# A change to a kernel

A Trainium2 kernel in raw Bass. Each change is traced through the code before it is run; then its result is given, and at the end why.

## The inputs

From the reference program:

~~~python
kernel_name = 'mk_flamingo_gated_d2_seqx_r8_7bd7d8'
~~~

The reference program's inputs, by name, type and shape:

~~~text
x: float32 [4, 256, 256]
ctx_2048: float32 [4, 256, 256]
g_xattn: float32 [2]
g_ffn: float32 [2]
L0_ffn_gate_w: float32 [256, 8]
L0_ffn_w1: float32 [8, 256, 128]
L0_ffn_b1: float32 [8, 128]
L0_ffn_w2: float32 [8, 128, 256]
L0_ffn_b2: float32 [8, 256]
L0_ffn_shared_w1: float32 [256, 256]
L0_ffn_shared_b1: float32 [256]
L0_ffn_shared_w2: float32 [256, 256]
L0_ffn_shared_b2: float32 [256]
L1_ffn_rw1: float32 [256, 128]
L1_ffn_rw2: float32 [128, 8]
L1_ffn_w1: float32 [8, 256, 1024]
L1_ffn_b1: float32 [8, 1024]
L1_ffn_w2: float32 [8, 1024, 256]
L1_ffn_b2: float32 [8, 256]
~~~

## The kernel

This version passes the check below. Parts that the changes do not touch are left out, as marked.

~~~python
from contextlib import ExitStack
import numpy as np
import concourse.bass as bass
from concourse import mybir
F32 = mybir.dt.float32
BF16 = mybir.dt.bfloat16
F16 = mybir.dt.float16
I32 = mybir.dt.int32
U32 = mybir.dt.uint32
ALU = mybir.AluOpType
ACT = mybir.ActivationFunctionType
AX = mybir.AxisListType
P = 128
# ... lines 14 to 17 left out
X_SCALE = 256.0
W_SCALE = 64.0
G_SCALE = 16.0
# ... lines 21 to 25 left out
    def __init__(self, sem, step=1):
        self.sem, self.step, self.n = sem, step, 0
# ... lines 28 to 31 left out
def flamingo(nc, x, ctx, ctx_t, gates2, gate_w, w1a, b1a, w2a, b2a, rw1, rw2, w1d, b1d, w2d, b2d, out):
    N, D = x.shape
    T = N // P
    KC = D // P
    E = gate_w.shape[2]
    B = 4
    S = N // B
    HT = T // 2
    CA = w1a.shape[1]
    with ExitStack() as stack:
        def sb(name, shape, dt):
            return stack.enter_context(nc.sbuf_tensor(name, shape, dt))
        def sem(name):
            return stack.enter_context(nc.semaphore(name))
# ... lines 46 to 48 left out
        HID = w1d.shape[3]
        HC8 = HID // P
        PAIRS = 2 * N
        TILES = PAIRS // P + E - 1
# ... lines 53 to 60 stand in the diff
        def at(kb, shape, dt):
            size = 1
            for n in shape:
                size *= n
            words = size * mybir.dt.size(dt) // 4
            o = int(kb * 256)
            v = arena[:, o:o + words].bitcast(dt) if dt != F32 else arena[:, o:o + words]
            if len(shape) == 1:
                return v
            names = "abcd"[:len(shape)]
            return v.rearrange(f"p ({' '.join(names)}) -> p {' '.join(names)}",
                               **{c: n for c, n in zip(names, shape)})
        X = sb("X", [P, T, D], F32)
        ident = sb("ident", [P, P], F32)
        ident_h = sb("ident_h", [P, P], F16)
# ... lines 76 to 78 left out
        tg = sb("tg", [P, 4], F32)
# ... lines 80 to 100 left out
        after = sb("after", [P, P], F32)
# ... lines 102 to 114 left out
        HV = sb("HV", [P, 2, D], F32)
        NUM = at(88, [D], F32)
        W1 = W1_[:, :].bitcast(F16).rearrange("p (e s k n) -> p e s k n", e=E, s=2, k=KC)
        W2 = at(0, [E, HC8, 2, D], F16)
        STG = sb("STG", [P, 2, HID], F32)
        DHS = at(24, [T, D], F32)
        DHL = at(64, [T, 2, D], F16)
# ... lines 122 to 136 stand in the diff
        RW2 = sb("RW2", [P, 2, E], F16)
        B1D = sb("B1D", [P, E, HC8], F32)
        GB = sb("GB", [P, E, HC8], F32)
# ... lines 140 to 143 left out
        iota_tile = sb("iota_tile", [P, TILES], F32)
# ... lines 145 to 148 left out
        DTOP = sb("DTOP", [P, T, 8], F32)
        DTOPI = sb("DTOPI", [P, T, 8], U32)
        DTOPF = sb("DTOPF", [P, T, 2], F32)
        M01 = at(112.5, [T, 2, E], F32)
# ... lines 153 to 159 left out
        BASE = sb("BASE", [P, E], F32)
        SLOTQ = sb("SLOTQ", [P, T, E], F32)
# ... lines 162 to 168 stand in the diff
        COEF = sb("COEF", [P, T, 3 * E], F32)
        CF = sb("CF", [P, 2, T, E], F32)
        WKD = sb("WKD", [P, 2, T], F32)
# ... lines 172 to 217 left out
        bank = [stack.enter_context(nc.psum_tensor(f"bank{i}", [P, 512], F32)) for i in range(8)]
# ... lines 219 to 295 left out
        s_o_used = sem("attention_used")
# ... lines 297 to 303 stand in the diff
        s_whi = sem("weights_high")
        s_wlo = sem("weights_low")
        s_wlate = sem("late_weights_low")
        s_dconst = sem("d_constants_made")
# ... lines 308 to 310 left out
        s_dhhi = sem("d_ln_high")
        s_dhl = sem("d_ln_split")
# ... lines 313 to 320 left out
        s_m = sem("choice_masks")
# ... lines 322 to 328 stand in the diff
        s_ce_sb = sem("idle_outputs_in_sbuf")
        s_coef = sem("coefficients_ready")
        s_cf_ps = sem("coefficients_transposed")
        s_cf = sem("coefficients_t_in_sbuf")
        s_base = sem("idle_share_product")
        s_base_used = sem("idle_share_added")
        s_xr = [sem(f"tile_rows_landed{i}") for i in range(2)]
        s_xt_ps = sem("tile_rows_transposed")
        s_xt = sem("tile_rows_t_in_sbuf")
        s_dup = sem("tile_up_product")
        s_dadd = sem("tile_up_in_sbuf")
        s_dg = sem("tile_gelu")
        s_dgh = sem("tile_hidden_high")
# ... lines 342 to 351 stand in the diff
        ROUTED = [sum(c < E for _, c in UNITS[:n + 1]) for n in range(2 * CA)]
# ... lines 353 to 355 left out
        BLOCKS = 4 * E
# ... lines 357 to 371 left out
        def _(sp):
            def load_weights(i):
                if i >= 2:
                    sp.wait_ge(s_wlo, i - 1)
                sp.dma_start(STG[:, i % 2], weight_block(i)[0]).then_inc(s_stg[i % 2], 16)
# ... lines 377 to 380 left out
            sp.dma_start(WRAW, w1a.rearrange("p c k h -> p (c k h)")).then_inc(s_wl0, 16)
            sp.dma_start(WRAW2, w2a.rearrange("p c d -> p (c d)")).then_inc(s_wl0, 16)
            sp.dma_start(B9[:, :], b2a).then_inc(s_wl0, 16)
            sp.dma_start(CN, ctx.rearrange("(t p) d -> p t d", p=P)).then_inc(s_ctx, 16)
# ... lines 385 to 392 stand in the diff
                             KS[:, :, k]).then_inc(s_kparts_out, 16)
            sp.wait_ge(s_kparts_out, 16 * KC)
# ... lines 395 to 402 left out
            sp.wait_ge(s_up, 2 * CA)
# ... lines 404 to 406 left out
            def load_minus_max(b):
                sp.wait_ge(s_nms, b + 1)
# ... lines 409 to 417 left out
            for b in range(2, B):
                sp.wait_ge(s_p2, 12 * (b - 1))
# ... lines 420 to 423 left out
            for i in range(MIDDLE, D_BLOCKS[0]):
# ... lines 425 to 454 stand in the diff
        def _(pool):
            nc.gpsimd.memset(ident[:, :], 0.0).then_inc(s_pool, 1)
            nc.gpsimd.memset(neg_half[:, :], -0.5).then_inc(s_const, 1)
            nc.gpsimd.iota(iota_e[:, :], [[1, E]], base=0, channel_multiplier=0,
                           allow_small_or_imprecise_dtypes=True).then_inc(s_const, 1)
            pool.wait_ge(s_pool, 1)
            nc.gpsimd.affine_select(out=ident[:, :], in_=ident[:, :], compare_op=ALU.not_equal,
                                    fill=1.0, base=0, pattern=[[-1, P]],
                                    channel_multiplier=1).then_inc(s_const, 1)
            pool.wait_ge(s_const, 3)
            nc.gpsimd.tensor_copy(ident_h[:, :], ident[:, :]).then_inc(s_const, 1)
            nc.gpsimd.tensor_copy(ident_b[:, :], ident[:, :]).then_inc(s_const, 1)
            nc.gpsimd.memset(HV[:, 0], 0.0).then_inc(s_zero, 1)
            nc.gpsimd.memset(neg_mask[:, :], 0.0).then_inc(s_pool, 1)
            nc.gpsimd.memset(ones[:, :], 1.0).then_inc(s_pool, 1)
            nc.gpsimd.iota(hidden_n[:, :], [[-P, 2]], base=S - 1, channel_multiplier=-1,
                           allow_small_or_imprecise_dtypes=True).then_inc(s_masks, 1)
            nc.gpsimd.memset(floor[:, :], CAUSAL_FILL).then_inc(s_pool, 1)
            pool.wait_ge(s_pool, 4)
            nc.gpsimd.affine_select(out=neg_mask[:, :], in_=neg_mask[:, :], compare_op=ALU.is_ge, fill=NEVER,
                                    base=0, pattern=[[-1, P]], channel_multiplier=1).then_inc(s_masks, 1)
            nc.gpsimd.affine_select(out=after[:, :], in_=ones[:, :], compare_op=ALU.is_gt, fill=0.0,
                                    base=0, pattern=[[-1, P]], channel_multiplier=1).then_inc(s_masks, 1)
            nc.gpsimd.affine_select(out=floor[:, 1:2], in_=floor[:, 1:2], compare_op=ALU.not_equal, fill=-3e38,
                                    base=1 - P, pattern=[[0, 1]], channel_multiplier=1).then_inc(s_masks, 1)
            pool.wait_ge(s_camax, 1)
            nc.gpsimd.partition_all_reduce(camax_all[:, :, :].rearrange("p a b -> p (a b)"),
                                           camax[:, :, :].rearrange("p a b -> p (a b)"), P,
                                           bass.bass_isa.ReduceOp.max).then_inc(s_camax_all, 1)
# ... lines 484 to 489 stand in the diff
                    nc.gpsimd.tensor_tensor(
                        HV[:, i].rearrange("p (h d) -> p h d", h=HEADS),
                        SUFV[:, 2 * b + i].rearrange("p (h d) -> p h d", h=HEADS),
                        WM[:, b % 2, i].unsqueeze(2).broadcast_to([P, HEADS, DH]), ALU.mult).then_inc(s_hv, 1)
# ... lines 494 to 507 left out
            nc.gpsimd.tensor_tensor(KR, CT, KS[:, 0], ALU.subtract).then_inc(s_kr, 1)
# ... lines 509 to 560 left out
            nc.gpsimd.iota(iota_tile[:, :], [[1, TILES]], base=0, channel_multiplier=0,
                           allow_small_or_imprecise_dtypes=True).then_inc(s_dconst, 1)
            nc.gpsimd.iota(iota_full[:, :], [[P, T]], base=0, channel_multiplier=0,
                           allow_small_or_imprecise_dtypes=True).then_inc(s_dconst, 1)
# ... lines 565 to 590 stand in the diff
            act.dma_start(g_raw[:, :], gates2.partition_broadcast(P)).then_inc(s_g, 16)
# ... lines 592 to 594 left out
            nc.scalar.activation(KS[:, 0], CT, ACT.Copy).then_inc(s_khi, 1)
            act.wait_ge(s_g, 16)
            nc.scalar.activation(tg[:, :], g_raw[:, :], ACT.Tanh).then_inc(s_tg, 1)
            act.wait_ge(s_wl0, 80)
            for raw, dst in ((WRAW, W1A[:, 0].rearrange("p c k h -> p (c k h)")),
                             (GWR.rearrange("p k e -> p (k e)"), GWA[:, 0].rearrange("p k e -> p (k e)")),
                             (WRAW2, WRAW2)):
                nc.scalar.activation(dst, raw, ACT.Copy, scale=W_SCALE).then_inc(s_act, 1)
            act.wait_ge(s_act, 3)
            nc.scalar.activation(W2A[:, 0].rearrange("p c d -> p (c d)"), WRAW2, ACT.Copy).then_inc(s_act, 1)
# ... lines 605 to 771 left out
            for t in range(HT, T):
# ... lines 773 to 776 left out
                if t == HT:
                    for src, dst in ((RW1R.rearrange("p k h -> p (k h)"), RW1[:, 0].rearrange("p k h -> p (k h)")),
                                     (RW2R[:, :], RW2[:, 0])):
                        act.wait_ge(s_dw_small, 64)
                        nc.scalar.activation(dst, src, ACT.Copy, scale=W_SCALE).then_inc(s_rwh, 1)
            for j in range(2, 4):
                rows_t_out(j)
            for h in range(2):
                act.wait_ge(s_r, h + 1)
                nc.scalar.activation(R32[:, h * 512:(h + 1) * 512], bank[4 + h][:, :], ACT.Gelu,
                                     scale=1.0 / (X_SCALE * W_SCALE)).then_inc(s_rg, 1)
# ... lines 788 to 790 left out
            nc.scalar.activation(PR[:, :, :], LG[:, :, :], ACT.Exp,
# ... lines 792 to 799 stand in the diff
                            act.wait_ge(s_dadd, UP_BANKS * j + c // 2 + 1)
                        x = GD[:, q, c * P:(c + 1) * P]
                        ins = nc.scalar.activation(x, x, ACT.Gelu, bias=B1D[:, e, c:c + 1],
                                                   scale=1.0 / (X_SCALE * W_SCALE))
                    ins.then_inc(s_dg, 1)
                for hb in range(2):
                    act.wait_ge(s_dg, 2 * j + hb + 1)
                    if not first:
# ... lines 808 to 821 stand in the diff
            for h in range(2):
                pe.wait_ge(s_xq, h + 1)
                v = bank[h][:, :].bitcast(BF16).rearrange("p (k t n) -> p k t n", k=KC, t=HT)
# ... lines 825 to 828 left out
            for t in range(T):
                if t % HT == 0:
                    pe.wait_ge(s_xqt, t // HT + 1)
# ... lines 832 to 1072 left out
            for t in range(T):
                pe.wait_ge(s_rhl, t // HT + 1)
                for n, (a, b) in enumerate(passes):
                    mm = nc.tensor.matmul(bank[6][:, t * E:(t + 1) * E], RHL[:, a, t * P:(t + 1) * P], RW2[:, b],
# ... lines 1077 to 1083 stand in the diff
            for t in range(T - 1):
                nc.tensor.matmul(rank[:, (t + 1) * E:].rearrange("p (t e) -> p t e", e=E), ones_b[:, :],
                                 MSB[:, t:t + 1].broadcast_to([P, T - 1 - t, E]), start=False,
                                 stop=t == T - 2, skip_group_check=True)
            for t in range(T):
# ... lines 1089 to 1114 stand in the diff
            def tile_up(j, q, e, first=False):
                pe.wait_ge(s_xt, j + 1)
                for hb in range(UP_BANKS):
                    if not first:
                        pe.wait_ge(s_dadd, UP_BANKS * j + hb - UP_BANKS + 1)
                    for c in (2 * hb, 2 * hb + 1):
                        o = up_bank[hb][:, (c % 2) * 2 * P:(c % 2 + 1) * 2 * P]
                        for k in range(KC):
                            nc.tensor.matmul(o, W1[:, e, 0, k, c * P:(c + 1) * P],
                                             XT[:, q, k].rearrange("p s n -> p (s n)"),
                                             start=(k == 0), stop=False, skip_group_check=True)
                            mm = nc.tensor.matmul(o[:, 0:P], W1[:, e, 1, k, c * P:(c + 1) * P], XT[:, q, k, 0],
# ... lines 1127 to 1134 stand in the diff
                    pe.wait_ge(s_dgl, 2 * j + hb + 1)
                    for c in range(4 * hb, 4 * hb + 4):
                        nc.tensor.matmul(bank[6 + q][:, :], GDL[:, q, 0, c * P:(c + 1) * P],
                                         W2[:, e, c].rearrange("p s d -> p (s d)"), start=(c == 0), stop=False,
                                         skip_group_check=True)
                        mm = nc.tensor.matmul(bank[6 + q][:, 0:D], GDL[:, q, 1, c * P:(c + 1) * P],
                                              W2[:, e, c, 0], start=False, stop=(c == HC8 - 1),
                                              skip_group_check=True)
                mm.then_inc(s_dd, 1)
            pe.wait_ge(s_eid, 1)
            transpose_tile(0, 0, 0, first=True)
# ... lines 1146 to 1152 stand in the diff
            with pe.Fori(0, LOOPS) as i:
                e_before = expert_of(UNROLL * i + HEAD - 1)
                for r in range(UNROLL):
# ... lines 1156 to 1162 left out
            for j in range(TAIL, TILES):
                e = expert_of(j)
                tile_up(j, j % 2, e)
                if j + 1 < TILES:
                    transpose_tile(j + 1, (j + 1) % 2, (j + 1) // 2)
# ... lines 1168 to 1184 stand in the diff
            def step(instruction):
                dve.wait_ge(s_dve, done.on(instruction))
            def mark(instruction):
                return done.on(instruction)
            def here():
                dve.wait_ge(s_dve, done.n)
            v = nc.vector
            def ln_variance(h, n, size=HT):
# ... lines 1193 to 1199 left out
                v.tensor_scalar(ve[:, ts], mv[:, ts, 1], EPS, None, ALU.add).then_inc(s_ve, 1)
# ... lines 1201 to 1211 left out
            def round_fp8(dst, val, tmp):
                step(round_step(val, tmp))
                step(v.tensor_tensor(val, val, tmp, ALU.add))
                return v.tensor_tensor(dst, val, tmp, ALU.subtract)
            dve.wait_ge(s_const, 3)
# ... lines 1217 to 1222 stand in the diff
            for h in range(2):
# ... lines 1224 to 1483 left out
            v.tensor_tensor(LG[:, :, :], LG[:, :, :], LM[:, :].unsqueeze(2).broadcast_to([P, T, E]),
                            ALU.subtract).then_inc(s_dl, 1)
# ... lines 1486 to 1496 left out
            for k in range(2):
                mark(v.tensor_tensor(M01[:, :, k], iota_e[:, :].unsqueeze(1).broadcast_to([P, T, E]),
                                     DTOPF[:, :, k:k + 1].broadcast_to([P, T, E]), ALU.is_equal))
            here()
            mark(v.tensor_copy(M01B[:, :, :, :].rearrange("p t k e -> p (t k e)"),
# ... lines 1502 to 1511 stand in the diff
            step(v.tensor_tensor_scan(ENDT[:, :], ones[:, 0:E], NT[:, :], 0.0, ALU.mult, ALU.add))
            step(v.tensor_tensor(BASE[:, :], ENDT[:, :], NT[:, :], ALU.subtract))
            step(v.tensor_scalar(BASE[:, :], BASE[:, :], float(P), None, ALU.mult))
            step(v.tensor_tensor(SLOTQ[:, :, :], bank[4][:, 0:T * E].rearrange("p (t e) -> p t e", e=E),
                                 BASE[:, :].unsqueeze(1).broadcast_to([P, T, E]), ALU.add))
            for k in range(2):
# ... lines 1518 to 1540 stand in the diff
                step(v.tensor_tensor(CF[:, k], CF[:, k], ACTV[:, k].unsqueeze(1).broadcast_to([P, T, E]), ALU.mult))
                step(v.tensor_tensor(CF[:, k], CF[:, k], DTOP[:, :, k:k + 1].broadcast_to([P, T, E]), ALU.mult))
# ... lines 1543 to 1546 left out
            v.tensor_tensor(COEF[:, :, 2 * E:3 * E], COEF[:, :, 0:E], SLOTQ[:, :, :], ALU.add).then_inc(s_coef, 1)
            for i in D_BLOCKS[-2:]:
                _, hi, lo = weight_block(i)
# ... lines 1550 to 1564 stand in the diff
                    dve.wait_ge(s_dgl, 2 * j - 2)
                for hb in range(UP_BANKS):
# ... lines 1567 to 1569 left out
                    v.tensor_reduce(half, o, AX.X, ALU.add).then_inc(s_dadd, 1)
            def split_hidden(j, q, hb):
                dve.wait_ge(s_dgh, 2 * j + hb + 1)
# ... lines 1573 to 1592 stand in the diff
                    add_halves(j, q)
# ... lines 1594 to 1621 stand in the diff
    tokens, d = x.shape[0] * x.shape[1], x.shape[2]
    k = d // P
    experts = L0_ffn_gate_w.shape[1]
# ... lines 1625 to 1646 left out
def kernel(**inputs):
    import concourse.bacc as bacc
    from concourse.bass_utils import run_bass_kernel_spmd
    shape = inputs["x"].shape
    nc = bacc.Bacc("TRN2", target_bir_lowering=False, num_devices=1)
    arrays, args = {}, []
    for name, a in lay_out(**{n: np.asarray(a) for n, a in inputs.items()}).items():
        a = np.ascontiguousarray(a)
# ... lines 1655 to 1661 stand in the diff
~~~

## The check

Each version is built for the chip and then run in the instruction-level simulator with its race detector on. The run must end, and the outputs must be finite and agree with the reference within bounds. A version can fail by a data race, a semaphore race, a deadlock, NaN or inf, wrong values, a read of memory that it has not written, or a refusal by the build. The simulator fills memory that was never written with NaN and refuses most reads of bytes that still belong to an earlier tile.

## Change 1, to the kernel above

~~~diff
--- before.py
+++ after.py
@@ -53,8 +53,8 @@
         HEAD, UNROLL = 3, 4
         LOOPS = (TILES - HEAD - 1) // UNROLL
         TAIL = HEAD + UNROLL * LOOPS
-        sorted_rows = nc.dram_tensor("sorted_rows", [TILES * P, D], U32).ap()
-        routed_rows = nc.dram_tensor("routed_rows", [TILES * P, D], F32).ap()
+        ROW = D + E
+        token_rows = nc.dram_tensor("token_rows", [N, ROW], U32).ap()
         k_parts = nc.dram_tensor("k_parts", [3, D, N], BF16).ap()
         W1_ = sb("W1", [P, 64 * 256], F32)
         arena = sb("arena", [P, 113 * 256], F32)
@@ -122,15 +122,37 @@
         DHT = at(16, [KC, 2, N], F16)
         R32 = at(88, [N], F32)
         RHL = at(92, [2, N], F16)
-        GB16 = at(96, [HC8, E, 2 * E], F16)
-        COEF_T = at(98, [N], F32)
-        B24 = at(102, [D], F32)
-        XR = at(104, [2, 2, D], F16)
-        XT = at(106, [2, KC, 2, P], F16)
-        YS = at(108, [2, D], F32)
+        GROUPS, LANE = 4, 32
+        GB16 = at(96, [HC8, E, LANE], F16)
+        COEF_T = at(100, [N], F32)
+        B24 = at(104, [D], F32)
+        BX = at(105, [D], F32)
+        XR = at(106, [2, ROW], U32)
+        XRH = XR.rearrange("p q w -> p (q w)").bitcast(F16).rearrange("p (q w) -> p q w", q=2)[:, :, 0:2 * D]
+        XRG = XR.rearrange("p q w -> p (q w)").bitcast(F32).rearrange("p (q w) -> p q w", q=2)[:, :, D:ROW]
+        XT = at(108.25, [2, KC, 2, P], F16)
+        YS = at(110.25, [2, D], F32)
+        AOH = at(88, [2 * T, P], F16)
+        BOH = at(92, [2 * T, TILES], F16)
+        E01 = at(93, [2 * T, TILES], F32)
+        EOF_ = at(94.5, [TILES, E], F32)
+        GIF = at(95.25, [TILES], F32)
+        SIZ = at(95.375, [TILES], F32)
+        SIF = at(95.5, [TILES], F32)
+        iota_p = sb("iota_p", [P, P], F16)
+        iota_slot = sb("iota_slot", [P, TILES], F32)
+        token1 = sb("token1", [P, T], F32)
+        spare1 = sb("spare1", [P, 1], F32)
+        fold = sb("fold", [P, 2 * E], F32)
+        SMOD = sb("SMOD", [P, 2, T], U32)
+        SMODF = sb("SMODF", [P, 2, T], F32)
+        SDIVF = sb("SDIVF", [P, 2, T], F32)
+        DWE = at(95.75, [T, E], F32)
+        GI = sb("GI", [P, TILES], U32)
+        SI = sb("SI", [P, TILES], U32)
+        WS = sb("WS", [P, 2], F32)
         GD = at(64, [2, HID], F32)
         GDL = at(88, [2, 2, HID], F16)
-        YG = at(72, [T, 2, D], F32)
         RW1R = at(97.5, [KC, P], F32)
         RW1 = at(111, [2, KC, P], F16)
         RW2R = sb("RW2R", [P, E], F32)
@@ -162,7 +184,6 @@
         SLOTM = sb("SLOTM", [P, 2, T, E], F32)
         SLOTF = sb("SLOTF", [P, 2, T], F32)
         SLOT = sb("SLOT", [P, 2, T], U32)
-        EOF_ = sb("EOF", [P, TILES, E], F32)
         EIDF = sb("EIDF", [P, TILES], F32)
         EID = sb("EID", [P, TILES], I32)
         ACTV = sb("ACTV", [P, 2, E], F32)
@@ -297,7 +318,7 @@
         s_hv = sem("hidden_share_ready")
         s_obank = sem("o_banks_cleared")
         s_zero = sem("zeros_made")
-        s_fill = sem("sorted_rows_cleared")
+        s_fill = sem("spare_rows_cleared")
         s_dw_small = sem("d_small_weights_landed")
         s_stg = [sem(f"weights_landed{i}") for i in range(2)]
         s_wscaled = sem("weights_scaled")
@@ -322,7 +343,17 @@
         s_rank = sem("ranks_counted")
         s_slot = sem("slots_ready")
         s_eid = sem("tile_experts_ready")
-        s_scat = sem("rows_scattered")
+        s_onehot = sem("slot_one_hots_ready")
+        s_inv = sem("slot_tokens_product")
+        s_gi = sem("slot_rows_ready")
+        s_dwe = sem("expert_weights_of_tokens")
+        s_rows = sem("token_rows_stored")
+        s_fold = sem("group_fold_made")
+        s_cg = sem("idle_outputs_by_group")
+        s_cg_sb = sem("idle_outputs_by_group_in_sbuf")
+        s_ws = sem("tile_row_weights")
+        s_ysa = sem("tile_output_low_weighted")
+        s_sc = sem("tile_output_added")
         s_gb = sem("gelu_of_b1")
         s_gb16 = sem("gelu_of_b1_spread")
         s_ce = sem("idle_outputs_product")
@@ -342,10 +373,6 @@
         s_dgl = sem("tile_hidden_split")
         s_dd = sem("tile_down_product")
         s_ys = sem("tile_output_in_sbuf")
-        s_yst = [sem(f"tile_output_stored{i}") for i in range(2)]
-        s_yg = [sem(f"routed_rows_gathered{t}") for t in range(T)]
-        s_xout = sem("out_tile_ready")
-        s_out_ready = sem("out_ready")
         s_out = sem("out_stored")
         block = stack.enter_context(nc.Block())
         UNITS = [(h, c) for h in range(2) for c in [*range(E, CA), *range(E)]]
@@ -385,8 +412,7 @@
             for i in range(2):
                 load_weights(i)
             sp.wait_ge(s_zero, 1)
-            sp.dma_start(sorted_rows.rearrange("(t p) d -> p t d", p=P),
-                         HV[:, 0].bitcast(U32).unsqueeze(1).broadcast_to([P, TILES, D])).then_inc(s_fill, 16)
+            sp.dma_start(out[N:N + P, :], HV[:, 0]).then_inc(s_fill, 16)
             sp.wait_ge(s_kparts, 1)
             for k in range(KC):
                 sp.dma_start(k_parts[:, k * P:(k + 1) * P, :].rearrange("s p n -> p s n"),
@@ -425,30 +451,17 @@
                 load_weights(i)
             for i in D_BLOCKS:
                 load_weights(i)
-            sp.wait_ge(s_scat, 16 * 2 * T)
-            def load_tile(j, q, first=False):
-                if not first:
-                    sp.wait_ge(s_xt_ps, j - 1)
-                sp.dma_start(XR[:, q].rearrange("p s d -> p (s d)").bitcast(U32),
-                             sorted_rows[bass.ds(j * P, P), :]).then_inc(s_xr[q], 16)
-            def store_tile(j, q):
-                sp.wait_ge(s_ys, j + 1)
-                sp.dma_start(routed_rows[bass.ds(j * P, P), :], YS[:, q]).then_inc(s_yst[q], 16)
-            for j in range(4):
-                load_tile(j, j % 2, first=j < 2)
-            store_tile(0, 0)
-            with sp.Fori(0, LOOPS) as i:
-                for r in range(UNROLL):
-                    load_tile(UNROLL * i + HEAD + r + 1, r % 2)
-                    store_tile(UNROLL * i + HEAD + r - 2, (r + 1) % 2)
-            for j in range(TAIL, TILES):
-                if j + 1 < TILES:
-                    load_tile(j + 1, (j + 1) % 2)
-                store_tile(j - 2, j % 2)
-            for j in range(TILES - 2, TILES):
-                store_tile(j, j % 2)
+            for h in range(2):
+                sp.wait_ge(s_dhl, HT * (h + 1))
+                sp.wait_ge(s_dhhi, HT * (h + 1))
+                sp.dma_start(token_rows[h * HT * P:(h + 1) * HT * P, 0:D].rearrange("(t p) w -> p t w", p=P),
+                             DHL[:, h * HT:(h + 1) * HT].rearrange("p t s d -> p t (s d)").bitcast(U32)
+                             ).then_inc(s_rows, 16)
+            sp.wait_ge(s_dwe, 1)
+            sp.dma_start(token_rows[:, D:ROW].rearrange("(t p) e -> p t e", p=P),
+                         DWE[:, :, :].bitcast(U32)).then_inc(s_rows, 16)
             for t in range(T):
-                sp.wait_ge(s_xout, t + 1)
+                sp.wait_ge(s_base_used, t + 1)
                 sp.dma_start(out[t * P:(t + 1) * P, :], X[:, t, :]).then_inc(s_out, 16)
             sp.wait_ge(s_out, 16 * T)
         @block.gpsimd
@@ -484,6 +497,8 @@
             def hidden_share(b):
                 pool.wait_ge(s_wm, b + 1)
                 pool.wait_ge(s_suf, T // 2)
+                if b == 0:
+                    pool.wait_ge(s_fill, 16)
                 if b:
                     pool.wait_ge(s_o_used, 2 * b)
                 for i in range(2):
@@ -565,26 +580,43 @@
             nc.gpsimd.tensor_copy(ones_b[:, :], ones[:, :]).then_inc(s_dconst, 1)
             nc.gpsimd.affine_select(out=before_b[:, :], in_=ones[:, :], compare_op=ALU.is_gt, fill=0.0,
                                     base=0, pattern=[[1, P]], channel_multiplier=-1).then_inc(s_dconst, 1)
+            nc.gpsimd.iota(iota_p[:, :], [[1, P]], base=0, channel_multiplier=0,
+                           allow_small_or_imprecise_dtypes=True).then_inc(s_dconst, 1)
+            nc.gpsimd.iota(iota_slot[:, :], [[P, TILES]], base=0, channel_multiplier=0,
+                           allow_small_or_imprecise_dtypes=True).then_inc(s_dconst, 1)
+            nc.gpsimd.iota(token1[:, :], [[P, T]], base=1, channel_multiplier=1,
+                           allow_small_or_imprecise_dtypes=True).then_inc(s_dconst, 1)
+            nc.gpsimd.iota(spare1[:, :], [[1, 1]], base=N + 1, channel_multiplier=1,
+                           allow_small_or_imprecise_dtypes=True).then_inc(s_dconst, 1)
             estimate_rstd(11, 3, 2)
             for i in D_BLOCKS[:-2]:
                 weights_low(i)
-            pool.wait_ge(s_fill, 16)
-            pool.wait_ge(s_slot, 1)
-            pool.wait_ge(s_dhl, T)
-            pool.wait_ge(s_dhhi, T)
-            for t in range(T):
-                for k in range(2):
-                    pool.indirect_dma_start(sorted_rows[:, :],
-                                            bass.IndirectOffsetOnAxis(ap=SLOT[:, k, t:t + 1], axis=0),
-                                            DHL[:, t].rearrange("p s d -> p (s d)").bitcast(U32), None
-                                            ).then_inc(s_scat, 16)
-            for q in range(2):
-                pool.wait_ge(s_yst[q], 16 * ((TILES + 1 - q) // 2))
-            for t in range(T):
-                for k in range(2):
-                    pool.indirect_dma_start(YG[:, t, k], None, routed_rows[:, :],
-                                            bass.IndirectOffsetOnAxis(ap=SLOT[:, k, t:t + 1], axis=0)
-                                            ).then_inc(s_yg[t], 16)
+            def gather_rows(j):
+                if j >= 2:
+                    pool.wait_ge(s_xt_ps, j - 1)
+                    pool.wait_ge(s_ws, j - 1)
+                pool.indirect_dma_start(XR[:, j % 2], None, token_rows[:, :],
+                                        bass.IndirectOffsetOnAxis(ap=GI[:, j:j + 1], axis=0)
+                                        ).then_inc(s_xr[j % 2], 16)
+            def add_to_out(j):
+                pool.wait_ge(s_ys, j + 1)
+                if j:
+                    pool.wait_ge(s_sc, 16 * j)
+                else:
+                    pool.wait_ge(s_gi, 2)
+                    pool.wait_ge(s_out, 16 * T)
+                    pool.wait_ge(s_fill, 16)
+                pool.indirect_dma_start(out[:, :], bass.IndirectOffsetOnAxis(ap=SI[:, j:j + 1], axis=0),
+                                        YS[:, j % 2], None, compute_op=ALU.add).then_inc(s_sc, 16)
+            pool.wait_ge(s_rows, 16 * 3)
+            pool.wait_ge(s_gi, 1)
+            for j in range(3):
+                gather_rows(j)
+            for j in range(TILES):
+                if j + 3 < TILES:
+                    gather_rows(j + 3)
+                add_to_out(j)
+            pool.wait_ge(s_sc, 16 * TILES)
         @block.scalar
         def _(act):
             act.dma_start(CT, ctx_t).then_inc(s_ct, 16)
@@ -792,8 +824,13 @@
                                  scale=1.0 / (G_SCALE * W_SCALE)).then_inc(s_ex, 1)
             for i in D_BLOCKS[3:]:
                 weights_split(i)
-            def tile_gelu(j, q, first=False):
+            def tile_gelu(j, q, m, first=False):
                 e = act.value_load(EID[0:1, bass.ds(j, 1)], min_val=0, max_val=E - 1)
+                act.wait_ge(s_xr[q], 16 * m + 16)
+                if not first:
+                    act.wait_ge(s_ysa, j - 1)
+                    act.wait_ge(s_ys, j - 1)
+                nc.scalar.activation(WS[:, q:q + 1], XRG[:, q, bass.ds(e, 1)], ACT.Copy).then_inc(s_ws, 1)
                 for hb in range(2):
                     for c in range(4 * hb, 4 * hb + 4):
                         if c % 2 == 0:
@@ -808,14 +845,26 @@
                         act.wait_ge(s_dd, j - 1)
                     nc.scalar.activation(GDL[:, q, 0, hb * 512:(hb + 1) * 512], GD[:, q, hb * 512:(hb + 1) * 512],
                                          ACT.Copy, scale=G_SCALE).then_inc(s_dgh, 1)
+            def low_out(j, q, first=False):
+                act.wait_ge(s_dd, j + 1)
+                act.wait_ge(s_ws, j + 1)
+                if not first:
+                    act.wait_ge(s_sc, 16 * (j - 1))
+                nc.scalar.activation(YS[:, q], bank[6 + q][:, D:2 * D], ACT.Copy,
+                                     scale=WS[:, q:q + 1]).then_inc(s_ysa, 1)
             act.wait_ge(s_eid, 1)
             for j in range(HEAD):
-                tile_gelu(j, j % 2, first=j < 2)
+                tile_gelu(j, j % 2, j // 2, first=j < 2)
+                if j:
+                    low_out(j - 1, (j - 1) % 2, first=True)
             with act.Fori(0, LOOPS) as i:
                 for r in range(UNROLL):
-                    tile_gelu(UNROLL * i + HEAD + r, (HEAD + r) % 2)
+                    tile_gelu(UNROLL * i + HEAD + r, (HEAD + r) % 2, UNROLL // 2 * i + (HEAD + r) // 2)
+                    low_out(UNROLL * i + HEAD + r - 1, (HEAD + r - 1) % 2)
             for j in range(TAIL, TILES):
-                tile_gelu(j, j % 2)
+                tile_gelu(j, j % 2, j // 2)
+                low_out(j - 1, (j - 1) % 2)
+            low_out(TILES - 1, (TILES - 1) % 2)
         @block.tensor
         def _(pe):
             pe.wait_ge(s_const, 5)
@@ -1077,7 +1126,7 @@
                                           start=(n == 0), stop=(n == 2))
             mm.then_inc(s_dlg, 1)
             pe.wait_ge(s_m, 1)
-            pe.wait_ge(s_dconst, 4)
+            pe.wait_ge(s_dconst, 8)
             rank = bank[4][:, 0:T * E]
             nc.tensor.matmul(rank, before_b[:, :], MSB[:, :, :].rearrange("p t e -> p (t e)"),
                              start=True, stop=False, skip_group_check=True)
@@ -1089,26 +1138,53 @@
                 mm = nc.tensor.matmul(bank[5][:, 0:2 * E], ones_b[:, :],
                                       M01B[:, t].rearrange("p k e -> p (k e)"), start=t == 0, stop=t == T - 1)
             mm.then_inc(s_rank, 1)
-            pe.wait_ge(s_gb16, 2)
-            experts = list(range(E // 2, E)) + list(range(E // 2))
-            for n, e in enumerate(experts):
-                if n == E // 2:
-                    pe.wait_ge(s_wlo, BLOCKS - 2)
-                    pe.wait_ge(s_wlate, 2)
-                for c in range(HC8):
-                    for s in range(2):
-                        mm = nc.tensor.matmul(bank[7][0:2 * E, 0:D], GB16[:, c, e], W2[:, e, c, s],
-                                              start=(n == 0 and c == 0 and s == 0),
-                                              stop=(n == E - 1 and c == HC8 - 1 and s == 1))
-            mm.then_inc(s_ce, 1)
+            pe.wait_ge(s_onehot, 3)
+            for i in range(2 * T):
+                mm = nc.tensor.matmul(bank[6][:, 0:TILES], AOH[:, i], BOH[:, i], start=i == 0, stop=i == 2 * T - 1)
+            mm.then_inc(s_inv, 1)
+            def idle_outputs():
+                pe.wait_ge(s_gb16, 2)
+                pe.wait_ge(s_wlo, BLOCKS - 2)
+                pe.wait_ge(s_wlate, 2)
+                for n in range(E // GROUPS):
+                    for c in range(HC8):
+                        for s in range(2):
+                            for g in range(GROUPS):
+                                e = E // GROUPS * g + n
+                                mm = nc.tensor.matmul(bank[7][LANE * g:LANE * (g + 1), 0:D], GB16[:, c, e], W2[:, e, c, s],
+                                                 start=(n == 0 and c == 0 and s == 0),
+                                                 stop=(n == 1 and c == HC8 - 1 and s == 1),
+                                                 skip_group_check=True)
+                                if e == E - 1 and c == HC8 - 1 and s == 1:
+                                    mm.then_inc(s_cg, 1)
+            def transpose_coefficients():
+                pe.wait_ge(s_coef, 1)
+                for t in range(T):
+                    mm = nc.tensor.transpose(bank[1 if t < HT else 6][0:3 * E, (t % HT) * P:(t % HT + 1) * P],
+                                             COEF[:, t], ident[:, :])
+                mm.then_inc(s_cf_ps, 1)
+            def fold_groups():
+                pe.wait_ge(s_fold, 1)
+                pe.wait_ge(s_cg_sb, 1)
+                nc.tensor.matmul(bank[7][0:2 * E, D:2 * D], fold[:, :], BX[:, :], start=True, stop=True).then_inc(s_ce, 1)
+            def idle_shares():
+                pe.wait_ge(s_ce_sb, 1)
+                pe.wait_ge(s_cf, 2)
+                for t in range(T):
+                    if t >= 4 and t % 2 == 0:
+                        pe.wait_ge(s_base_used, t - 2)
+                    mm = nc.tensor.matmul(bank[7 if t % 4 < 2 else 1][:, t % 2 * D:(t % 2 + 1) * D],
+                                          COEF_T[0:3 * E, t * P:(t + 1) * P], B24[0:3 * E, :], start=True, stop=True)
+                    if t % 2:
+                        mm.then_inc(s_base, 1)
             def transpose_tile(j, q, m, first=False):
                 pe.wait_ge(s_xr[q], 16 * m + 16)
                 if not first:
-                    pe.wait_ge(s_xt, j - 1)
-                v = bank[q][:, :].bitcast(F16)[:, 0:4 * P].rearrange("p (k s n) -> p k s n", k=KC, s=2)
+                    pe.wait_ge(s_xt, j)
+                v = bank[0][:, :].bitcast(F16)[:, q * 4 * P:(q + 1) * 4 * P].rearrange("p (k s n) -> p k s n", k=KC, s=2)
                 for k in range(KC):
                     for s in range(2):
-                        mm = nc.tensor.transpose(v[:, k, s], XR[:, q, s, k * P:(k + 1) * P], ident_h[:, :])
+                        mm = nc.tensor.transpose(v[:, k, s], XRH[:, q, s * D + k * P:s * D + (k + 1) * P], ident_h[:, :])
                 mm.then_inc(s_xt_ps, 1)
             def expert_of(j):
                 return pe.value_load(EID[0:1, bass.ds(j, 1)], min_val=0, max_val=E - 1)
@@ -1127,8 +1203,10 @@
                                                   start=False, stop=(k == KC - 1), skip_group_check=True)
                     mm.then_inc(s_dup, 1)
             def tile_down(j, q, e, first=False):
+                if first and q == 0:
+                    pe.wait_ge(s_cf, 2)
                 if first and q:
-                    pe.wait_ge(s_ce_sb, 1)
+                    pe.wait_ge(s_base_used, T)
                 if not first:
                     pe.wait_ge(s_ys, j - 1)
                 for hb in range(2):
@@ -1146,7 +1224,13 @@
             for j in range(HEAD):
                 e = expert_of(j)
                 tile_up(j, j % 2, e, first=j == 0)
-                transpose_tile(j + 1, (j + 1) % 2, (j + 1) // 2, first=j == 0)
+                transpose_tile(j + 1, (j + 1) % 2, (j + 1) // 2)
+                if j == 0:
+                    idle_outputs()
+                    transpose_coefficients()
+                    fold_groups()
+                if j == 1:
+                    idle_shares()
                 if j:
                     tile_down(j - 1, (j - 1) % 2, e_before, first=True)
                 e_before = e
@@ -1168,17 +1252,6 @@
                 tile_down(j - 1, (j - 1) % 2, e_before)
                 e_before = e
             tile_down(TILES - 1, (TILES - 1) % 2, e_before)
-            pe.wait_ge(s_coef, 1)
-            for t in range(T):
-                mm = nc.tensor.transpose(bank[2 + t // 4][0:3 * E, (t % 4) * P:(t % 4 + 1) * P], COEF[:, t],
-                                         ident[:, :])
-            mm.then_inc(s_cf_ps, 1)
-            pe.wait_ge(s_cf, 2)
-            for t in range(T):
-                if t >= 2:
-                    pe.wait_ge(s_base_used, t - 1)
-                nc.tensor.matmul(bank[4 + t % 2][:, 0:D], COEF_T[0:3 * E, t * P:(t + 1) * P], B24[0:3 * E, :],
-                                 start=True, stop=True).then_inc(s_base, 1)
         @block.vector
         def _(dve):
             done = Count(s_dve)
@@ -1217,6 +1290,8 @@
             with nc.allow_low_precision("ones and zeros"):
                 v.tensor_reduce(select[:, :], ident[0:3 * (E + 1), 0:3 * (E + 1)].rearrange("p (s e) -> p e s", s=3),
                                 AX.X, ALU.add).then_inc(s_sel, 1)
+            v.tensor_reduce(fold[:, :], ident[:, :].rearrange("p (g m) -> p m g", g=GROUPS)[:, 0:2 * E], AX.X,
+                            ALU.add).then_inc(s_fold, 1)
             dve.wait_ge(s_ct, 16)
             v.tensor_reduce(camax[:, :, :], CT.rearrange("p k (t n) -> p k t n", t=T), AX.X, ALU.max,
                             apply_absolute_value=True).then_inc(s_camax, 1)
@@ -1502,10 +1577,19 @@
                                M01[:, :, :, :].rearrange("p t k e -> p (t k e)")))
             v.tensor_tensor(MSB[:, :, :], M01[:, :, 0], M01[:, :, 1], ALU.add).then_inc(s_m, 1)
             here()
+            for k in range(2):
+                mark(v.tensor_scalar(WKD[:, k], DTOP[:, :, k], tg[:, 3:4], 1.0 / (G_SCALE * W_SCALE),
+                                     ALU.mult, ALU.mult))
+            here()
+            for k in range(2):
+                mark(v.tensor_tensor(SLOTM[:, k], M01[:, :, k], WKD[:, k].unsqueeze(2).broadcast_to([P, T, E]), ALU.mult))
+            here()
+            v.tensor_tensor(DWE[:, :, :], SLOTM[:, 0], SLOTM[:, 1], ALU.add).then_inc(s_dwe, 1)
+            dve.wait_ge(s_dwe, 1)
             dve.wait_ge(s_rank, 1)
             step(v.tensor_copy(NE01[:, :, :].rearrange("p k e -> p (k e)"), bank[5][:, 0:2 * E]))
             step(v.tensor_tensor(NE[:, :], NE01[:, 0], NE01[:, 1], ALU.add))
-            dve.wait_ge(s_dconst, 4)
+            dve.wait_ge(s_dconst, 8)
             step(v.tensor_tensor(USED[:, :, :], NE[:, :].unsqueeze(2).broadcast_to([P, E, T]),
                                  iota_full[:, :].unsqueeze(1).broadcast_to([P, E, T]), ALU.is_gt))
             step(v.tensor_reduce(NT[:, :], USED[:, :, :], AX.X, ALU.add))
@@ -1518,23 +1602,39 @@
                 mark(v.tensor_tensor(SLOTM[:, k], M01[:, :, k], SLOTQ[:, :, :], ALU.mult))
             here()
             step(v.tensor_reduce(SLOTF[:, :, :], SLOTM[:, :, :, :], AX.X, ALU.add))
-            v.tensor_copy(SLOT[:, :, :], SLOTF[:, :, :]).then_inc(s_slot, 1)
-            step(v.tensor_tensor(EOF_[:, :, :], iota_tile[:, :].unsqueeze(2).broadcast_to([P, TILES, E]),
+            step(v.tensor_copy(SLOT[:, :, :], SLOTF[:, :, :]))
+            step(v.tensor_scalar(SMOD[:, :, :], SLOT[:, :, :], P - 1, None, ALU.bitwise_and))
+            step(v.tensor_copy(SMODF[:, :, :], SMOD[:, :, :]))
+            step(v.tensor_tensor(SDIVF[:, :, :], SLOTF[:, :, :], SMODF[:, :, :], ALU.subtract))
+            flat2 = lambda a: a[:, :, :].rearrange("p k t -> p (k t)")
+            step(v.tensor_tensor(E01, iota_slot[:, :].unsqueeze(1).broadcast_to([P, 2 * T, TILES]),
+                                 flat2(SDIVF).unsqueeze(2).broadcast_to([P, 2 * T, TILES]), ALU.is_equal))
+            v.tensor_tensor(AOH, iota_p[:, :].unsqueeze(1).broadcast_to([P, 2 * T, P]),
+                            flat2(SMODF).unsqueeze(2).broadcast_to([P, 2 * T, P]), ALU.is_equal).then_inc(s_onehot, 1)
+            for k in range(2):
+                v.tensor_tensor(BOH[:, k * T:(k + 1) * T], E01[:, k * T:(k + 1) * T],
+                                token1[:, :].unsqueeze(2).broadcast_to([P, T, TILES]), ALU.mult).then_inc(s_onehot, 1)
+            step(v.tensor_tensor(EOF_, iota_tile[:, :].unsqueeze(2).broadcast_to([P, TILES, E]),
                                  ENDT[:, :].unsqueeze(1).broadcast_to([P, TILES, E]), ALU.is_ge))
-            step(v.tensor_reduce(EIDF[:, :], EOF_[:, :, :], AX.X, ALU.add))
+            step(v.tensor_reduce(EIDF[:, :], EOF_, AX.X, ALU.add))
             step(v.tensor_scalar(EIDF[:, :], EIDF[:, :], float(E - 1), None, ALU.min))
             v.tensor_copy(EID[:, :], EIDF[:, :]).then_inc(s_eid, 1)
+            dve.wait_ge(s_inv, 1)
+            slot_token1 = bank[6][:, 0:TILES]
+            step(v.tensor_scalar(GIF, slot_token1, -1.0, 0.0, ALU.add, ALU.max))
+            v.tensor_copy(GI[:, :], GIF).then_inc(s_gi, 1)
+            step(v.tensor_scalar(SIZ, slot_token1, 0.0, spare1[:, 0:1], ALU.is_equal, ALU.mult))
+            step(v.scalar_tensor_tensor(out=SIF, in0=slot_token1, scalar=-1.0, in1=SIZ,
+                                        op0=ALU.add, op1=ALU.add))
+            v.tensor_copy(SI[:, :], SIF).then_inc(s_gi, 1)
             dve.wait_ge(s_gb, 1)
             step(v.tensor_scalar(GBH[:, :, :], GB[:, :, :], G_SCALE, None, ALU.mult))
             step(v.scalar_tensor_tensor(out=GBL[:, :, :], in0=GB[:, :, :], scalar=G_SCALE, in1=GBH[:, :, :],
                                         op0=ALU.mult, op1=ALU.subtract))
             step(v.memset(GB16.rearrange("p c e x -> p (c e x)").bitcast(F32), 0.0))
             for s, part in enumerate((GBH, GBL)):
-                spread = GB16.rearrange("p c e x -> p c (e x)")[:, :, s * E::2 * E + 1]
+                spread = GB16.rearrange("p c e x -> p c (e x)")[:, :, s * E::LANE + 1]
                 v.tensor_copy(spread, part[:, :, :].rearrange("p e c -> p c e")).then_inc(s_gb16, 1)
-            for k in range(2):
-                mark(v.tensor_scalar(WKD[:, k], DTOP[:, :, k], tg[:, 3:4], 1.0 / (G_SCALE * W_SCALE),
-                                     ALU.mult, ALU.mult))
             step(v.tensor_scalar(ACTV[:, :, :], NE01[:, :, :], 0.0, None, ALU.is_gt))
             for k in range(2):
                 step(v.tensor_scalar(CF[:, k], M01[:, :, k], -1.0, 1.0, ALU.mult, ALU.add))
@@ -1550,15 +1650,28 @@
                 dve.wait_ge(s_whi, i + 1)
                 v.tensor_tensor(lo, STG[:, i % 2].rearrange("p (c d) -> p c d", d=D), hi,
                                 ALU.subtract).then_inc(s_wlate, 1)
-            dve.wait_ge(s_ce, 1)
-            v.tensor_scalar(B24[0:2 * E, :], bank[7][0:2 * E, 0:D], 1.0 / (G_SCALE * W_SCALE), None,
-                            ALU.mult).then_inc(s_ce_sb, 1)
+            def idle_outputs_out():
+                dve.wait_ge(s_cg, 1)
+                v.tensor_scalar(BX[:, :], bank[7][:, 0:D], 1.0 / (G_SCALE * W_SCALE), None,
+                                ALU.mult).then_inc(s_cg_sb, 1)
+                dve.wait_ge(s_cf_ps, 1)
+                for h in range(2):
+                    v.tensor_copy(COEF_T[0:3 * E, h * 512:(h + 1) * 512], bank[(1, 6)[h]][0:3 * E, :]
+                                  ).then_inc(s_cf, 1)
+                dve.wait_ge(s_ce, 1)
+                v.tensor_copy(B24[0:2 * E, :], bank[7][0:2 * E, D:2 * D]).then_inc(s_ce_sb, 1)
+            def add_idle_shares():
+                for t in range(T):
+                    dve.wait_ge(s_base, t // 2 + 1)
+                    v.scalar_tensor_tensor(out=X[:, t], in0=bank[7 if t % 4 < 2 else 1][:, t % 2 * D:(t % 2 + 1) * D],
+                                           scalar=tg[:, 3:4], in1=X[:, t], op0=ALU.mult,
+                                           op1=ALU.add).then_inc(s_base_used, 1)
             def rows_t(j, q, first=False):
                 dve.wait_ge(s_xt_ps, j + 1)
                 if not first:
                     dve.wait_ge(s_dup, UP_BANKS * (j - 1))
                 v.tensor_copy(XT[:, q].rearrange("p k s n -> p (k s n)"),
-                              bank[q][:, :].bitcast(F16)[:, 0:4 * P]).then_inc(s_xt, 1)
+                              bank[0][:, :].bitcast(F16)[:, q * 4 * P:(q + 1) * 4 * P]).then_inc(s_xt, 1)
             def add_halves(j, q, first=False):
                 if not first:
                     dve.wait_ge(s_dgh, 2 * j - 2)
@@ -1573,20 +1686,22 @@
                 hi, lo = (GDL[:, q, s, hb * 512:(hb + 1) * 512] for s in range(2))
                 v.scalar_tensor_tensor(out=lo, in0=GD[:, q, hb * 512:(hb + 1) * 512], scalar=G_SCALE, in1=hi,
                                        op0=ALU.mult, op1=ALU.subtract).then_inc(s_dgl, 1)
-            def tile_out(j, q, m, first=False):
-                dve.wait_ge(s_dd, j + 1)
-                if not first:
-                    dve.wait_ge(s_yst[q], 16 * m)
-                v.tensor_reduce(YS[:, q], bank[6 + q][:, :].rearrange("p (s d) -> p d s", s=2), AX.X,
-                                ALU.add).then_inc(s_ys, 1)
+            def tile_out(j, q):
+                dve.wait_ge(s_ysa, j + 1)
+                v.scalar_tensor_tensor(out=YS[:, q], in0=bank[6 + q][:, 0:D], scalar=WS[:, q:q + 1], in1=YS[:, q],
+                                       op0=ALU.mult, op1=ALU.add).then_inc(s_ys, 1)
             rows_t(0, 0, first=True)
             for j in range(HEAD):
                 add_halves(j, j % 2, first=j < 2)
                 rows_t(j + 1, (j + 1) % 2, first=j == 0)
                 for hb in range(2):
                     split_hidden(j, j % 2, hb)
+                if j == 0:
+                    idle_outputs_out()
+                if j == 1:
+                    add_idle_shares()
                 if j:
-                    tile_out(j - 1, (j - 1) % 2, 0, first=True)
+                    tile_out(j - 1, (j - 1) % 2)
             with dve.Fori(0, LOOPS) as i:
                 for r in range(UNROLL):
                     j, q = UNROLL * i + HEAD + r, (HEAD + r) % 2
@@ -1594,28 +1709,15 @@
                     rows_t(j + 1, 1 - q)
                     for hb in range(2):
                         split_hidden(j, q, hb)
-                    tile_out(j - 1, 1 - q, UNROLL // 2 * i + (HEAD + r - 1) // 2)
+                    tile_out(j - 1, 1 - q)
             for j in range(TAIL, TILES):
                 add_halves(j, j % 2)
                 if j + 1 < TILES:
                     rows_t(j + 1, (j + 1) % 2)
                 for hb in range(2):
                     split_hidden(j, j % 2, hb)
-                tile_out(j - 1, (j - 1) % 2, (j - 1) // 2)
-            tile_out(TILES - 1, (TILES - 1) % 2, (TILES - 1) // 2)
-            dve.wait_ge(s_cf_ps, 1)
-            for h in range(2):
-                v.tensor_copy(COEF_T[0:3 * E, h * 512:(h + 1) * 512], bank[2 + h][0:3 * E, :]).then_inc(s_cf, 1)
-            for t in range(T):
-                dve.wait_ge(s_base, t + 1)
-                v.scalar_tensor_tensor(out=X[:, t], in0=bank[4 + t % 2][:, 0:D], scalar=tg[:, 3:4], in1=X[:, t],
-                                       op0=ALU.mult, op1=ALU.add).then_inc(s_base_used, 1)
-            for t in range(T):
-                dve.wait_ge(s_yg[t], 32)
-                step(v.scalar_tensor_tensor(out=X[:, t], in0=YG[:, t, 0], scalar=WKD[:, 0, t:t + 1], in1=X[:, t],
-                                            op0=ALU.mult, op1=ALU.add))
-                v.scalar_tensor_tensor(out=X[:, t], in0=YG[:, t, 1], scalar=WKD[:, 1, t:t + 1], in1=X[:, t],
-                                       op0=ALU.mult, op1=ALU.add).then_inc(s_xout, 1)
+                tile_out(j - 1, (j - 1) % 2)
+            tile_out(TILES - 1, (TILES - 1) % 2)
 def lay_out(x, ctx_2048, g_xattn, g_ffn, L0_ffn_gate_w, L0_ffn_w1, L0_ffn_b1, L0_ffn_w2, L0_ffn_b2,
             L0_ffn_shared_w1, L0_ffn_shared_b1, L0_ffn_shared_w2, L0_ffn_shared_b2,
             L1_ffn_rw1, L1_ffn_rw2, L1_ffn_w1, L1_ffn_b1, L1_ffn_w2, L1_ffn_b2):
@@ -1655,7 +1757,8 @@
         arrays[f"in_{name}_dram"] = a
         args.append(nc.dram_tensor(f"in_{name}_dram", a.shape, mybir.dt.from_np(a.dtype),
                                    kind="ExternalInput").ap())
-    args.append(nc.dram_tensor("out_dram", (shape[0] * shape[1], shape[2]), F32, kind="ExternalOutput").ap())
+    tokens = shape[0] * shape[1]
+    args.append(nc.dram_tensor("out_dram", (tokens + P, shape[2]), F32, kind="ExternalOutput").ap())
     flamingo(nc, *args)
     result = run_bass_kernel_spmd(nc, [arrays], core_ids=[0])
-    return result.results[0]["out_dram"].reshape(shape)
+    return result.results[0]["out_dram"][:tokens].reshape(shape)
~~~

### Trace

1. Hunks in order.
- `sorted_rows`/`routed_rows` give way to `token_rows` [N, D+E].
- Arena: `GB16` widens; `COEF_T`, `B24`, `XR`, `XT`, `YS` move; `BX`, `AOH`, `BOH`, `E01`, `EOF_`, `GIF`, `SIZ`, `SIF`, `DWE` are new; `YG` goes. Small `sb` tensors are added.
- Semaphores: 13 removed or replaced, 11 added.
- SP: clears spare rows of `out`, stores `token_rows`, then stores X.
- Pool: four iotas, gathers by `GI`, accumulating scatters by `SI`.
- ACT: `WS` and `low_out`.
- PE: inverse product in bank 6, idle outputs in bank 7 by quadrant, coefficient transposes in banks 1 and 6, tile transposes all in bank 0.
- DVE: weights, one-hots, indices, idle shares, `tile_out`.
- `out_dram` gains P rows.

2. Shapes. `W1_` holds 64 KiB and `R32` at 88 is followed by `RHL` at 92, which fits D=256, KC=2, HID=1024, E=8, N=1024, T=8; then TILES=23, ROW=264, LOOPS=4, TAIL=19. Arena in KiB: GB16 96–100, COEF_T 100–104, B24 104–105, BX 105–106, XR (2112 B) 106–108.0625, XT 108.25–110.25, YS 110.25–112.25, M01 112.5–113. AOH 88–92, BOH 92–92.72, E01 93–94.44, EOF_ 94.5–95.22, GIF, SIZ, SIF below 95.6, DWE 95.75–96. The new temporaries do not overlap each other.

3. Do the temporaries collide with RHL (92–96) or GDL (88–96)? RHL's reads end at `s_dlg`, before the masks exist. GDL is first written by ACT after `s_dg`, behind `s_dadd`, behind DVE's later instructions and PE's tile work. PE issues the AOH/BOH product first, and DVE waits `s_inv`. DWE's DMA raises `s_rows`, which Pool awaits (48) before any gather. Ordered. DHL under GD closes through the same `s_rows` chain.

4. B24 moves from 102 to 104, and its rows 16..23 are loaded in a part left out. Whether 104–105 is free at that load cannot be read here. The same holds for 98.5–100 under the larger GB16. No printed buffer is live there.

5. Inverse permutation. `SMOD` is slot & 127, `SDIVF` is slot minus that, and `iota_slot` is 128*tile. AOH selects the row and BOH carries token+1, at most 1024, exact in F16. Output [128, 23] fits bank 6. An empty slot gives 0: GI=max(-1,0)=0 and SI=-1+(N+1+p)=N+p. A filled slot gives its token. Are indices unique within one scatter? A token picks an expert once and a tile has one expert; spare rows differ by p. Unique, as the Trainium skill's DMA page requires for accumulate-add.

6. Spread and fold. `s * E::LANE + 1` over 256 gives 0,33,...,231 and 8,...,239: eight each, so GB16[c,e] has columns e and 8+e. For g=0..3 and n=0..1, e=2g+n covers 0..7. Each quadrant's first matmul has `start`, and the PSUM page puts the zero region at bank × written quadrants, so groups do not clear one another. The e=7, c=7, s=1 matmul is issued last and raises `s_cg`; TensorE matmuls complete in program order. `fold[p,m]` is 1 where p%32==m, so the fold sums the four groups. All 128 partitions of BX are written.

7. Bank 6: logits, then the inverse product, read by DVE before `s_coef`; transposes wait `s_coef`; `tile_down(0)` waits `s_cf` 2. Bank 7: BX read, then fold behind `s_cg_sb`; B24 copy, then shares behind `s_ce_sb`; t=4 waits `s_base_used` 2, t=6 waits 4 for bank 1; `tile_down(1)` waits 8. DVE reads a pair only after its odd matmul raises `s_base`. Bank 0: `transpose_tile(j)` waits `s_xt` j, so the previous copy out has ended. No simultaneous access.

8. Weights: `tile_up(0)` now precedes the `s_wlo` wait. Can it meet unfinished W1? SP's last `load_weights(31)` waits `s_wlo` 30, and only then are `token_rows` DMAs issued. Pool waits those, then gathers, and PE waits the gather. Thus 30 low parts are complete. The two late blocks are viewed `(c d)`, d=D, hence W2; `idle_outputs` waits `s_wlate` 2 before any `tile_down`. Closed.

9. XR cycle. Gather 2 waits `s_xt_ps` 1 and `s_ws` 1, so both readers of slot 0 have passed `s_xr[0]`≥16 and finished. Gather j waits j-1 on both, so only one DMA per semaphore is in flight. XRH takes words 0..255 as s,d halves; XRG takes words 256..263, the eight weights. No partial-count mix.

10. WS and YS. `tile_gelu(2)` waits `s_ysa` 1 and `s_ys` 1 before replacing WS[0]. `low_out(2)` waits `s_sc` 16, scatter 0, before YS[0] is reused. A middle trip, j=11: m=2*2+3//2=5=11//2; `low_out(10)` waits 16*9, scatter 8. At the end j=22, then `low_out(22)` waits 16*21. DVE reads bank 6+q after `s_ysa`, so ACT and DVE do not collide there.

11. Deadlock at the start? PE at j=1 does `tile_up(1)`, transpose 2, shares, `tile_down(0)`. Shares at t=4 need DVE past `split_hidden(1)`, which needs ACT's `tile_gelu(1)`, requiring only `tile_up(1)`. ACT then reaches `low_out(0)`, needing `tile_down(0)`. DVE's `rows_t(2)` needs gather 2, which needs only `s_ws` 1. No cycle.

12. Deadlock later? Pool at j gathers j+3, needing `s_ws` j+2, the gelu of tile j+1. That needs output j-1 and, through the preceding `low_out(j-1)`, scatter j-3. Pool has already issued scatter j-1. Scatter j needs `low_out(j)`, which needs scatter j-2. Closed, also at j=19, the last gather (22).

13. Output. X rows wait `s_base_used` t+1; Pool waits `s_out` 128 and `s_fill` before the first accumulate, and each accumulate waits the earlier one's full 16. The accumulate is issued by Pool, as the DMA page demands. Spare rows start zero, and `hidden_share(0)` now waits `s_fill` before replacing HV.

14. Values. `DWE` folds tg and 1/(G_SCALE*W_SCALE), selected by expert e; YS is (low+high)*w. SLOTM's reuse waits `s_dwe`. WKD follows `here()`. `s_dconst` now totals 8 and both printed waits ask 8. The bitwise operation is on U32; scales are [P,1] F32. The new small SBUF tensors take 832 B a partition against the removed 736 B EOF, a growth of about 100 B. All legal as printed.

15. Weighing. No printed line fails. The riskiest new access is the accumulating scatter into `out`, closed by `pool.wait_ge(s_out, 16 * T)` and `pool.wait_ge(s_sc, 16 * j)`. The remaining risk is the moved arena ranges against unseen buffers, and builder acceptance of partition-96 outputs. Expected: a pass.

Verdict before the run: it passes the check (chance of passing: 73 in 100).

### Result

The version passed the check. It also gave the right result on a Trainium2 chip.

## Why change 1 passed

A near version failed with a data race:

~~~text
PsumBankConflict: PSUM bank conflict (core 0): DVE READ(bank7) and the earlier PE WRITE(bank7) both use PSUM bank 7, partitions 0-31, and nothing orders them: the earlier instruction is PE instruction #1487 and engine DVE is only synchronized with PE instructions through #1486.
Prior Instruction I-4464 :  PE Matmult out=[dt.float32@bank7_set+256:[[512, 128], [1, 256]]] in=[dt.float32@arena_set+26624:[[28928, 24], [1, 256]], dt.float32@arena_set+25728:[[28928, 24], [1, 128]]] start_tensor_calc=True stop_tensor_calc=True tile_size=(32, 128) tile_position=(0, 0)  update:S[idle_share_product]++1
[cut]
~~~

From that version to this one:

~~~diff
--- before.py
+++ after.py
@@ -1172,12 +1172,14 @@
                 pe.wait_ge(s_cf, 2)
                 for t in range(T):
-                    if t >= 4:
-                        pe.wait_ge(s_base_used, t - 3)
-                    nc.tensor.matmul(bank[7 if t % 4 < 2 else 1][:, t % 2 * D:(t % 2 + 1) * D],
-                                     COEF_T[0:3 * E, t * P:(t + 1) * P], B24[0:3 * E, :], start=True, stop=True).then_inc(s_base, 1)
+                    if t >= 4 and t % 2 == 0:
+                        pe.wait_ge(s_base_used, t - 2)
+                    mm = nc.tensor.matmul(bank[7 if t % 4 < 2 else 1][:, t % 2 * D:(t % 2 + 1) * D],
+                                          COEF_T[0:3 * E, t * P:(t + 1) * P], B24[0:3 * E, :], start=True, stop=True)
+                    if t % 2:
+                        mm.then_inc(s_base, 1)
             def transpose_tile(j, q, m, first=False):
                 pe.wait_ge(s_xr[q], 16 * m + 16)
                 if not first:
-                    pe.wait_ge(s_xt, j - 1)
+                    pe.wait_ge(s_xt, j)
                 v = bank[0][:, :].bitcast(F16)[:, q * 4 * P:(q + 1) * 4 * P].rearrange("p (k s n) -> p k s n", k=KC, s=2)
                 for k in range(KC):
@@ -1223,5 +1225,5 @@
                 e = expert_of(j)
                 tile_up(j, j % 2, e, first=j == 0)
-                transpose_tile(j + 1, (j + 1) % 2, (j + 1) // 2, first=j == 0)
+                transpose_tile(j + 1, (j + 1) % 2, (j + 1) // 2)
                 if j == 0:
                     idle_outputs()
@@ -1661,5 +1663,5 @@
             def add_idle_shares():
                 for t in range(T):
-                    dve.wait_ge(s_base, t + 1)
+                    dve.wait_ge(s_base, t // 2 + 1)
                     v.scalar_tensor_tensor(out=X[:, t], in0=bank[7 if t % 4 < 2 else 1][:, t % 2 * D:(t % 2 + 1) * D],
                                            scalar=tg[:, 3:4], in1=X[:, t], op0=ALU.mult,
~~~

The most fragile place is the idle shares. Each pair of results fills both halves of one PSUM bank: `bank[7 if t % 4 < 2 else 1][:, t % 2 * D:(t % 2 + 1) * D]`.

The rule comes from the PSUM page of the Trainium skill, and the message agrees: two engines must not touch one bank × quadrant at once, even at disjoint columns.

In the near version every matmul raised `s_base`, and DVE read share t at `dve.wait_ge(s_base, t + 1)`. The t=0 read could therefore run while PE wrote t=1 into the other half of bank 7. The message names that write: output at `bank7_set+256`, `B24` at `arena_set+26624` (104*256) and `COEF_T` at `arena_set+25728` (100*256 + 128). DVE was synchronized only through #1486, not #1487. The read is thus t=0's, from the first half.

Now `if t % 2:` raises `s_base` after the odd matmul, and DVE waits `t // 2 + 1`, so neither half is read until both are written. In the other direction, `pe.wait_ge(s_base_used, t - 2)` at even t from 4 makes PE wait for both reads of the bank's previous pair. The old `t - 3` waited at t=4 for the first read only.

The near version on a chip: not run.

The trace in hindsight. The forecast was right. Step 7 decided it: it waits "only after its odd matmul raises `s_base`", and the reverse waits 2 and 4 recount correctly.

Step 11 is false twice. "needs only `s_ws` 1": gather 2 also waits `s_xt_ps` 1, plus Pool's earlier `s_rows` and `s_gi` waits. "requiring only `tile_up(1)`": `tile_gelu(1)` also waits `s_xr[1]` at 16 and `s_dadd`. None of these closes a cycle.

Steps 4 and 8 rested on left-out lines: the moved arena ranges, and the order in `D_BLOCKS`. The build and simulator pass settles the doubt about outputs at partition 96 and shows no fault from the arena moves; the chip run gave the right result.

To carry over. When two PSUM results come to share one bank, check that the producer's increment follows the last write to that bank, and that its next write waits for every read of it; disjoint columns do not help.
